# A change to a kernel

A Trainium2 kernel in Tile. Each change is traced through the code before it is run; then its result is given, and at the end why.

## The inputs

From the reference program:

~~~python
kernel_name = 'mk_adj_resnorm_d2_adj_256_fabafa'
def setup_inputs(seed: int = 0):
    np.random.seed(seed)
    _w = jnp.asarray
    def _rec_inputs():
        import jax
        import jax.numpy as jnp
        _gk = jax.random.key(seed)
        x = -0.0002928 + 1 * jax.random.normal(jax.random.fold_in(_gk, 1), (16, 1024, 256), jnp.float32)
        _a = jax.random.bernoulli(jax.random.fold_in(_gk, 2), 0.03125, (1024, 1024))
        _a = jnp.logical_or(_a, jnp.swapaxes(_a, -1, -2))
        _a = jnp.logical_or(_a, jnp.eye(1024, dtype=bool))
        _af = _a.astype(jnp.float32)
        _af = _af * jax.random.uniform(jax.random.fold_in(_gk, 3), (1024, 1024), jnp.float32, 0.05, 5.06092)
        adj = _af
        return x, adj
    x, adj = _rec_inputs()
    def _L0_gnn_setup():
        import jax, jax.numpy as jnp
        import numpy as np
        HEADS = 4
        key = jax.random.key(seed)
        k1, k2, k3 = jax.random.split(key, 3)
        B, N, C = (16, 1024, 256)
        x = jax.random.normal(k1, (B, N, C), dtype=jnp.float32)
        para = jnp.ones((1, C, 32, 32), dtype=jnp.float32)
        adj = jax.random.normal(k2, (N, N), dtype=jnp.float32)
        kv_w = jax.random.normal(k3, (C, 2 * C), dtype=jnp.float32) * 0.02
        return {'x': x, 'para': para, 'adj': adj, 'kv_w': kv_w}
    _L0_gnn_all = _L0_gnn_setup()
    _L0_gnn_in = {k: v for k, v in _L0_gnn_all.items() if k in ('para', 'kv_w', )}
    del _L0_gnn_all
    def _L1_gnn_setup():
        import jax, jax.numpy as jnp
        import numpy as np
        EPS = 1e-05
        def _batchnorm(x, gamma, beta):
            mu = jnp.mean(x, axis=0)
            var = jnp.var(x, axis=0)
            return (x - mu) * jax.lax.rsqrt(var + EPS) * gamma + beta
        key = jax.random.key(seed)
        ks = jax.random.split(key, 4)
        b, n, d, h, o = (32, 2048, 256, 512, 256)
        features = jax.random.normal(ks[0], (b, n, d), dtype=jnp.float32)
        A = jax.random.uniform(ks[1], (n, n), dtype=jnp.float32)
        lim1 = float(np.sqrt(6.0 / (d + h)))
        W1 = jax.random.uniform(ks[2], (h, d), minval=-lim1, maxval=lim1, dtype=jnp.float32)
        b1 = jnp.zeros((h,), jnp.float32)
        lim2 = float(np.sqrt(6.0 / (h + o)))
        W2 = jax.random.uniform(ks[3], (o, h), minval=-lim2, maxval=lim2, dtype=jnp.float32)
        b2 = jnp.zeros((o,), jnp.float32)
        g1 = jnp.ones((h,), jnp.float32)
        be1 = jnp.zeros((h,), jnp.float32)
        g2 = jnp.ones((o,), jnp.float32)
        be2 = jnp.zeros((o,), jnp.float32)
        return {'features': features, 'A': A, 'W1': W1, 'b1': b1, 'g1': g1, 'be1': be1, 'W2': W2, 'b2': b2, 'g2': g2, 'be2': be2}
    _L1_gnn_all = _L1_gnn_setup()
    _L1_gnn_in = {k: v for k, v in _L1_gnn_all.items() if k in ('W1', 'b1', 'g1', 'be1', 'W2', 'b2', 'g2', 'be2', )}
    del _L1_gnn_all
    return {
        "x": x,
        "adj": adj,
        "L0_gnn_para": _L0_gnn_in["para"],
        "L0_gnn_kv_w": _L0_gnn_in["kv_w"],
        "L1_gnn_W1": _L1_gnn_in["W1"],
        "L1_gnn_b1": _L1_gnn_in["b1"],
        "L1_gnn_g1": _L1_gnn_in["g1"],
        "L1_gnn_be1": _L1_gnn_in["be1"],
        "L1_gnn_W2": _L1_gnn_in["W2"],
        "L1_gnn_b2": _L1_gnn_in["b2"],
        "L1_gnn_g2": _L1_gnn_in["g2"],
        "L1_gnn_be2": _L1_gnn_in["be2"],
    }
~~~

## The kernel

This version passes the check below. Parts that the changes do not touch are left out, as marked.

~~~python
from contextlib import ExitStack
import numpy as np
import concourse.bass as bass
import concourse.tile as tile
from concourse import mybir
from concourse.masks import make_identity
from concourse._compat import with_exitstack
F32 = mybir.dt.float32
I32 = mybir.dt.int32
AF = mybir.ActivationFunctionType
ALU = mybir.AluOpType
AX = mybir.AxisListType
PSUM = bass.MemoryType.PSUM
DRAM = bass.MemoryType.DRAM
P = 128
HALF = 512
# ... lines 17 to 35 left out
):
    nc = tc.nc
    B, N, C = x.shape
    H = 4
    D = C // H
    NCH = N // P
# ... lines 42 to 45 left out
    const = ctx.enter_context(tc.tile_pool(name="g_const", bufs=1))
# ... lines 47 to 50 left out
    ps_o = ctx.enter_context(tc.tile_pool(name="g_ps_o", bufs=2, space=PSUM))
    def tile_s(name):
        return ps_s.tile([P, N], F32, tag="s", name=name)
    def tile_t(name):
        return ps_t.tile([P, HALF], F32, tag="t", name=name)
    def tile_o(name):
        return ps_o.tile([P, D], F32, tag="o", name=name)
    x1_d = [dram.tile([P, NCH, C], F32, tag=f"x1_{b}", name=f"x1_{b}") for b in range(B)]
    h_d = [dram.tile([P, HC, N], F32, tag=f"h_{b}", name=f"h_{b}") for b in range(B)]
    ident = const.tile([P, P], F32, name="ident")
    make_identity(nc, ident)
    mean_w = const.tile([P, P], F32, name="mean_w")
    nc.gpsimd.memset(mean_w, 1.0 / C)
    ones = const.tile([P, 1], F32, name="ones")
    nc.gpsimd.memset(ones, 1.0)
    mhalf = const.tile([P, NCH], F32, name="mhalf")
    nc.gpsimd.memset(mhalf, -0.5)
    def rsqrt(dst, src, eps):
        n = dst.shape[1]
        if eps:
            nc.gpsimd.tensor_scalar(dst, src, eps, None, ALU.add)
            src = dst
        nc.gpsimd.tensor_tensor(dst, src, mhalf[:, :n], ALU.pow)
    def layernorm(t, name):
# ... lines 75 to 81 left out
        for n in range(NCH):
            nc.vector.tensor_scalar(
                t[:, n, :], t[:, n, :], mv[:, n, 0:1], rstd[:, n : n + 1], ALU.subtract, ALU.mult
            )
    cols = {}
    def load_columns():
# ... lines 88 to 90 left out
        ):
            cols[name] = const.tile([P, k], F32, name=f"col_{name}")
            nc.gpsimd.dma_start(cols[name], src.rearrange("(k p) -> p k", p=P))
    w1T = const.tile([P, CC, FH], F32, name="w1T")
    w2T = const.tile([P, HC, C], F32, name="w2T")
# ... lines 96 to 98 left out
    with (
        tc.tile_pool(name="g_l0c", bufs=1) as l0c,
        tc.tile_pool(name="g_xp", bufs=3) as xp,
        tc.tile_pool(name="g_xTp", bufs=2) as xTp,
        tc.tile_pool(name="g_crp", bufs=1) as crp,
        tc.tile_pool(name="g_wgp", bufs=NCH) as wgp,
        tc.tile_pool(name="g_qkv", bufs=2) as qkv,
        tc.tile_pool(name="g_pp", bufs=3) as pp,
        tc.tile_pool(name="g_ptp", bufs=3) as ptp,
    ):
# ... lines 109 to 120 left out
        def prologue(b):
# ... lines 122 to 126 left out
            def begin():
                s["xT"] = xTp.tile([P, CC, N], F32, tag="xT", name=f"xT_{b}")
                csum = small.tile([P, NCH], F32, tag="csum", name=f"csum_{b}")
                nc.vector.tensor_reduce(csum, xt, AX.X, ALU.add)
                s["ncol"] = small.tile([P, NCH], F32, tag="ncol", name=f"ncol_{b}")
                nc.vector.tensor_scalar(s["ncol"], csum, -1.0 / C, None, ALU.mult)
            def transpose_x(c, half):
# ... lines 134 to 138 left out
                nc.vector.tensor_copy(s["xT"][:, c, half * HALF : (half + 1) * HALF], pt)
            def row_means():
                ps = tile_s(f"pcr_{b}")
                for half in range(2):
                    hs = slice(half * HALF, (half + 1) * HALF)
# ... lines 144 to 149 left out
            def weights(n):
# ... lines 151 to 153 left out
                nc.vector.scalar_tensor_tensor(
                    w, w, 1.0, adj_s[:, n, :], op0=ALU.subtract, op1=ALU.mult
                )
                s["wg", n] = w
            def graph_mm(c, part):
# ... lines 159 to 163 left out
                for n in range(4 * part, 4 * part + 4):
                    for half in range(2):
                        hs = slice(half * HALF, (half + 1) * HALF)
# ... lines 167 to 170 left out
                if part == 1:
                    q = s["qT"][:, c, :]
                    nc.vector.scalar_tensor_tensor(
                        q, ps, -scale, para_s[:, c, :], op0=ALU.mult, op1=ALU.mult
                    )
                    nc.scalar.activation(q, q, AF.Relu)
            def keys(kc):
# ... lines 178 to 180 left out
                for c in range(CC):
                    for half in range(2):
                        hs = slice(half * HALF, (half + 1) * HALF)
# ... lines 184 to 219 left out
        def scores(i):
# ... lines 221 to 224 left out
            for half in range(2):
                hs = slice(half * HALF, (half + 1) * HALF)
# ... lines 227 to 232 left out
            p = pp.tile([P, N], F32, tag="p", name=f"p_{i}")
# ... lines 234 to 254 left out
        def outputs(i):
            b, h, n = units[i]
            s, a = st[b], A.pop(i)
# ... lines 258 to 263 left out
            xs = s["x"][:, n, hs]
            nc.vector.scalar_tensor_tensor(xs, po, a["rden"], xs, op0=ALU.mult, op1=ALU.add)
# ... lines 266 to 274 left out
        for i in range(len(units)):
# ... lines 276 to 284 left out
            if pending:
                f, a = pending.pop(0)
# ... lines 287 to 301 left out
    bn1_st = const.tile([P, HC, 2 * B, 6], F32, name="bn1_st")
    bn2_st = const.tile([P, CC, 2 * B, 6], F32, name="bn2_st")
    with (
        tc.tile_pool(name="g_wl", bufs=1) as wl,
        tc.tile_pool(name="g_ah", bufs=1) as ah,
        tc.tile_pool(name="g_x1p", bufs=3) as x1p,
        tc.tile_pool(name="g_aggp", bufs=2) as aggp,
        tc.tile_pool(name="g_hp", bufs=2) as hp,
    ):
# ... lines 311 to 316 left out
        scr = ah.tile([P, P], F32, name="scr")
        ahT = ah.tile([P, NCH, N], F32, name="ahT")
        for n in range(NCH):
            blk = adj_s[:, n, n * P : (n + 1) * P]
            nc.vector.tensor_add(blk, blk, ident)
            nc.vector.scalar_tensor_tensor(
                scr, blk, 1.0, ident, op0=ALU.mult, op1=ALU.mult, accum_out=diag[:, n : n + 1]
            )
            nc.vector.tensor_reduce(rows[:, n : n + 1], adj_s[:, n, :], AX.X, ALU.add)
# ... lines 326 to 335 left out
        for n in range(NCH):
            nc.vector.tensor_scalar(adj_s[:, n, :], adj_s[:, n, :], dinv[:, n : n + 1], None, ALU.mult)
        for m in range(NCH):
            for half in range(2):
# ... lines 340 to 344 left out
                nc.vector.tensor_scalar(
                    ahT[:, m, half * HALF : (half + 1) * HALF], pt, dinv[:, m : m + 1], None, ALU.mult
                )
        agg = {}
        def aggregate(b):
# ... lines 350 to 352 left out
            for c in range(CC):
                ps = tile_s(f"pagg_{b}_{c}")
                for m in range(NCH):
                    for half in range(2):
                        hs = slice(half * HALF, (half + 1) * HALF)
# ... lines 358 to 363 left out
        def linear1(b):
            t = agg.pop(b)
            ht = hp.tile([P, HC, N], F32, tag="h", name=f"hw_{b}")
            for k in range(HC):
                ps = tile_s(f"ph_{b}_{k}")
                for c in range(CC):
                    for half in range(2):
                        hs = slice(half * HALF, (half + 1) * HALF)
# ... lines 372 to 376 left out
                for half in range(2):
                    nc.vector.bn_stats(
                        bn1_st[:, k, 2 * b + half, :], ht[:, k, half * HALF : (half + 1) * HALF]
# ... lines 380 to 387 left out
    def batchnorm_coeffs(stats, gamma, k, name):
        mv = const.tile([P, k, 2], F32, name=f"{name}_mv")
        sg = const.tile([P, k], F32, name=f"{name}_sg")
# ... lines 391 to 395 left out
    with tc.tile_pool(name="g_o2p", bufs=1) as o2p:
# ... lines 397 to 399 left out
        with tc.tile_pool(name="g_hl", bufs=3) as hl:
            mv1, sg1 = batchnorm_coeffs(bn1_st, cols["g1"], HC, "bn1")
            for b in range(B):
                ht = hl.tile([P, HC, N], F32, tag="hl", name=f"hl_{b}")
                nc.sync.dma_start(ht, h_d[b])
                for k in range(HC):
                    nc.vector.tensor_scalar(
                        ht[:, k, :], ht[:, k, :], mv1[:, k, 0:1], sg1[:, k : k + 1],
                        ALU.subtract, ALU.mult,
# ... lines 409 to 412 left out
                for c in range(CC):
                    ps = tile_s(f"po2_{b}_{c}")
                    for k in range(HC):
                        for half in range(2):
                            hs = slice(half * HALF, (half + 1) * HALF)
# ... lines 418 to 424 left out
                    for half in range(2):
                        nc.vector.bn_stats(
                            bn2_st[:, c, 2 * b + half, :],
                            o2T[b][:, c, half * HALF : (half + 1) * HALF],
                        )
        with tc.tile_pool(name="g_fin", bufs=4) as fin:
            mv2, sg2 = batchnorm_coeffs(bn2_st, cols["g2"], CC, "bn2")
            for b in range(B):
                xt = fin.tile([P, NCH, C], F32, tag="xf", name=f"xf_{b}")
                nc.sync.dma_start(xt, x1_d[b])
                for c in range(CC):
                    o = o2T[b][:, c, :]
                    nc.vector.tensor_scalar(
                        o, o, mv2[:, c, 0:1], sg2[:, c : c + 1], ALU.subtract, ALU.mult
                    )
                    nc.scalar.activation(o, o, AF.Identity, bias=cols["be2"][:, c : c + 1])
                for pair in range(NCH // 2):
# ... lines 442 to 449 left out
                    xs = xt[:, 2 * pair : 2 * pair + 2, :].rearrange("p n c -> p (n c)")
                    nc.vector.tensor_add(xs, pt, xs)
# ... lines 452 to 471 left out
):
    nc = tc.nc
    B, N, C = x.shape
    H = 4
    D = C // H
    NCH = N // P
# ... lines 478 to 481 left out
    const = ctx.enter_context(tc.tile_pool(name="const", bufs=1))
# ... lines 483 to 493 left out
    def tile_t(name):
        return psum["t"].tile([P, HALF], F32, tag="t", name=name)
    def tile_o(name):
        return psum["o"].tile([P, HALF], F32, tag="o", name=name)
# ... lines 498 to 500 left out
    den_d = [dram.tile([H, HALF], F32, tag=f"den_{g}", name=f"den_{g}") for g in range(2 * B)]
    h_d = [dram.tile([P, HC, N], F32, tag=f"h_{b}", name=f"h_{b}") for b in range(B)]
    SQ = 32
    NQ = P // SQ
    o_d = [
        dram.tile([NQ, SQ, HALF // SQ, SQ], F32, tag=f"o_{g}", name=f"o_{g}")
        for g in range(2 * B * H // 2)
    ]
    ident = const.tile([P, P], F32, name="ident")
    make_identity(nc, ident)
    ones = const.tile([P, D], F32, name="ones")
    nc.gpsimd.memset(ones, 1.0)
    mhalf = const.tile([P, NCH], F32, name="mhalf")
    nc.gpsimd.memset(mhalf, -0.5)
    def rsqrt(dst, src, eps):
        n = dst.shape[1]
        if eps:
            nc.gpsimd.tensor_scalar(dst, src, eps, None, ALU.add)
            src = dst
        nc.gpsimd.tensor_tensor(dst, src, mhalf[:, :n], ALU.pow)
    def layernorm(t, name):
# ... lines 522 to 528 left out
        for n in range(NCH):
            nc.vector.tensor_scalar(
                t[:, n, :], t[:, n, :], mv[:, n, 0:1], rstd[:, n : n + 1], ALU.subtract, ALU.mult
            )
    def layernorm_steps(t, name):
# ... lines 534 to 537 left out
        def statistics(ns=range(NCH)):
# ... lines 539 to 544 left out
            nc.gpsimd.tensor_tensor(nmr, mv[:, :, 0], rstd, ALU.mult)
            nc.gpsimd.tensor_scalar(nmr, nmr, -1.0, None, ALU.mult)
        def apply(ns=range(NCH)):
            for n in ns:
                nc.scalar.activation(
                    t[:, n, :], t[:, n, :], AF.Identity,
                    bias=nmr[:, n : n + 1], scale=rstd[:, n : n + 1],
                )
        return statistics, apply
    def products(name, bank, out, mm, temps, bias):
        t = {}
        def add(dst, ps, src, b):
            if b is None:
                nc.vector.tensor_add(dst, ps, src)
            else:
                nc.vector.scalar_tensor_tensor(dst, ps, b, src, op0=ALU.add, op1=ALU.add)
        up, low = bias or (None, None)
        def p1():
            t["a"] = bank(f"a_{name}")
            mm(1, t["a"], True)
            t["p1"] = temps("p1", name)
            nc.scalar.copy(t["p1"], t["a"])
        def p6():
            t["b"] = bank(f"b_{name}")
            mm(6, t["b"], True)
            t["u2"] = temps("u2", name)
            add(t["u2"], t["b"], t["p1"], up)
        def p2():
            mm(2, t["a"], False)
            if up is None:
                nc.scalar.copy(out[0], t["a"])
            else:
                nc.scalar.activation(out[0], t["a"], AF.Identity, bias=up)
        def p7():
            mm(7, t["b"], False)
            t["u3"] = temps("u3", name)
            add(t["u3"], t["b"], t["p1"], low)
        def p5():
            t["c"] = bank(f"c_{name}")
            mm(5, t["c"], True)
            nc.vector.tensor_add(out[3], t["c"], t["u3"])
        def p4():
            mm(4, t["b"], False)
            add(out[2], t["b"], t["p1"], low)
        def p3():
            mm(3, t["c"], False)
            nc.vector.tensor_add(out[1], t["c"], t["u2"])
        return [p1, p6, p2, p7, p5, p4, p3]
    def left_sums(eng, S, a11, a12, a21, a22):
        eng.tensor_tensor(S[0], a21, a22, ALU.add)
        eng.tensor_tensor(S[1], S[0], a11, ALU.subtract)
        eng.tensor_tensor(S[2], a11, a21, ALU.subtract)
        eng.tensor_tensor(S[3], a12, S[1], ALU.subtract)
    def right_sums(eng, T, b11, b12, b21, b22):
        eng.tensor_tensor(T[0], b12, b11, ALU.subtract)
        eng.tensor_tensor(T[1], b22, T[0], ALU.subtract)
        eng.tensor_tensor(T[2], b22, b12, ALU.subtract)
        eng.tensor_tensor(T[3], b21, T[1], ALU.subtract)
    H0, H1 = slice(0, HALF), slice(HALF, N)
    C0, C1 = slice(0, P), slice(P, C)
    M0, M1 = slice(0, NCH // 2), slice(NCH // 2, NCH)
    cols = {}
    def load_columns():
        for name, src, k in (
            ("b1", b1, HC), ("g1", g1, HC), ("be1", be1, HC),
            ("b2", b2, CC), ("g2", g2, CC), ("be2", be2, CC),
        ):
            cols[name] = const.tile([P, k], F32, name=f"col_{name}")
            nc.gpsimd.dma_start(cols[name], src.rearrange("(k p) -> p k", p=P))
    pap = ctx.enter_context(tc.tile_pool(name="pap", bufs=1))
    xp = ctx.enter_context(tc.tile_pool(name="xp", bufs=3))
    graph = ExitStack()
    crp = graph.enter_context(tc.tile_pool(name="crp", bufs=1))
    wgp = graph.enter_context(tc.tile_pool(name="wgp", bufs=NCH))
    adjp = graph.enter_context(tc.tile_pool(name="adjp", bufs=1))
    xTp = graph.enter_context(tc.tile_pool(name="xTp", bufs=1))
    ncol = const.tile([P, 2, SQ], F32, name="ncol")
    nc.gpsimd.memset(ncol[:, 0], 0.0)
    r_all = const.tile([P, B * H, 4, 2], F32, name="r_all")
    with (
# ... lines 625 to 633 stand in the diff
        adj_s = adjp.tile([P, NCH, N], F32, tag="adj", name="adj_s")
        para_s = pap.tile([P, CC, N], F32, tag="pa", name="para_s")
        kvw_s = l0c.tile([P, CC, 2 * C], F32, name="kvw_s")
        st = {}
        def load_x(b):
            t = xp.tile([P, NCH, C], F32, tag="x", name=f"x_{b}")
            src = x[b].rearrange("(n p) c -> p n c", p=P)
            if b == 0:
                for n in range(0, NCH, 4):
                    nc.sync.dma_start(t[:, n : n + 4, :], src[:, n : n + 4, :])
            else:
                nc.sync.dma_start(t, src)
            st[b] = {"x": t}
        def load_squares(b, c):
            xs = st[b]["xS", c] = xsp.tile([P, N // SQ, SQ], F32, tag="xS", name=f"xS_{b}_{c}")
            src = x[b].rearrange("(j k) (c q i) -> c q k j i", k=SQ, q=NQ, i=SQ)
            for q in range(NQ):
                nc.sync.dma_start(xs[q * SQ : (q + 1) * SQ], src[c, q])
        load_x(0)
        nc.sync.dma_start(kvw_s, kv_w.rearrange("(c p) k -> p c k", p=P))
        adj_src = adj.rearrange("(n p) m -> p n m", p=P)
        nc.sync.dma_start(adj_s[:, :2, :], adj_src[:, :2, :])
        load_columns()
        def load_rest():
            for n in range(2, NCH, 2):
                nc.sync.dma_start(adj_s[:, n : n + 2, :], adj_src[:, n : n + 2, :])
                if n == 2:
                    load_x(1)
            nc.sync.dma_start(para_s, para.rearrange("o (c p) i j -> p (o c) (i j)", p=P))
        def column_to_row(row_d):
            nc.vector.transpose(ncol[:, 1], ncol[:, 0])
            dst = row_d.rearrange("o (n q i) -> q (o n) i", q=NQ, i=SQ)
            for q in range(NQ):
                nc.sync.dma_start(dst[q], ncol[q * SQ : q * SQ + NCH, 1])
        def prologue(b):
            s = st[b]
            xt = s["x"]
            first, steps, side = [], [], []
            def step(f, *a):
                steps.append((f, a))
            def begin():
                csum = small.tile([P, NCH], F32, tag="csum", name=f"csum_{b}")
                nc.vector.tensor_reduce(csum, xt, AX.X, ALU.add)
                s["ccol"] = small.tile([P, NCH], F32, tag="ccol", name=f"ccol_{b}")
                nc.vector.tensor_scalar(s["ccol"], csum, 1.0 / C, None, ALU.mult)
                nc.vector.tensor_scalar(ncol[:, 0, :NCH], csum, -1.0 / C, None, ALU.mult)
                column_to_row(c_d[b])
                pool, tag = (crp, "crow") if b else (accp, "acc")
                s["crow"] = pool.tile([P, N], F32, tag=tag, name=f"crow_{b}")
                nc.sync.dma_start(s["crow"], c_d[b][0].partition_broadcast(P))
            def transpose_x(c, half):
                if c == 0 and half == 0:
                    s["xT"] = xTp.tile([P, CC, N], F32, tag="xT", name=f"xT_{b}")
                pt = tile_t(f"pxT_{b}_{c}_{half}")
                for j in range(4):
                    nc.tensor.transpose(
                        pt[:, j * P : (j + 1) * P], xt[:, 4 * half + j, c * P : (c + 1) * P], ident
                    )
                nc.scalar.copy(s["xT"][:, c, half * HALF : (half + 1) * HALF], pt)
            def transpose_squares(c):
                if c == 0:
                    s["xT"] = xTp.tile([P, CC, N], F32, tag="xT", name=f"xT_{b}")
                nc.vector.transpose(
                    s["xT"][:, c, :], s["xS", c].rearrange("p j i -> p (j i)")
                )
            def weights_abs(n):
                w = wgp.tile([P, N], F32, tag="wg", name=f"wg_{b}_{n}")
                nc.scalar.activation(w, s["crow"], AF.Abs, bias=s["ccol"][:, n : n + 1])
                s["wg", n] = w
            def weights_tanh(n):
                w = s["wg", n]
                nc.scalar.activation(w, w, AF.Tanh, scale=0.5)
            def weights_adj(n):
                w = s["wg", n]
                nc.vector.scalar_tensor_tensor(
                    w, w, 1.0, adj_s[:, n, :], op0=ALU.subtract, op1=ALU.mult
                )
            A11, A12 = xt[:, M0, C0], xt[:, M1, C0]
            A21, A22 = xt[:, M0, C1], xt[:, M1, C1]
            def lo(i, hs):
# ... lines 714 to 717 left out
            def left_first():
                s["S"] = xsp.tile([P, 2, NCH // 2, P], F32, tag="xS", name=f"S_{b}")
                s2, s4 = s["S"][:, 0], s["S"][:, 1]
                nc.vector.tensor_tensor(s2, A21, A22, ALU.add)
# ... lines 722 to 725 left out
            def left_last():
                nc.vector.tensor_tensor(s["S"][:, 0], A21, A22, ALU.add)
# ... lines 728 to 795 left out
            def queries(c, hs, ps):
                q = s["qT"][:, c, hs]
                nc.vector.scalar_tensor_tensor(
                    q, ps, -scale, para_s[:, c, hs], op0=ALU.mult, op1=ALU.mult
# ... lines 800 to 808 left out
                        nc.tensor.matmul(
                            s["pg"][2 * c + half], xt[:, n, c * P : (c + 1) * P], s["wg", n][:, hs],
                            start=(n == 0), stop=(n == NCH - 1),
                        )
                if n == NCH - 1:
                    for c in range(CC):
                        for half, hs in enumerate((H0, H1)):
                            queries(c, hs, s["pg"][2 * c + half])
            def keys(kc, half):
                if kc == 0 and half == 0:
                    s["kT"] = qkv.tile([P, CC, N], F32, tag="kT", name=f"kT_{b}")
                ps = tile_t(f"pk_{b}_{kc}_{half}")
                hs = slice(half * HALF, (half + 1) * HALF)
                for c in range(CC):
                    nc.tensor.matmul(
                        ps, kvw_s[:, c, kc * P : (kc + 1) * P], s["xT"][:, c, hs],
                        start=(c == 0), stop=(c == CC - 1),
                    )
                nc.scalar.copy(s["kT"][:, kc, hs], ps)
            def values(pair):
                if pair == 0:
                    s["v"] = qkv.tile([P, NCH, C], F32, tag="v", name=f"v_{b}")
                pt = tile_t(f"pv_{b}_{pair}")
                for j in range(2):
                    n = 2 * pair + j
                    for c in range(CC):
                        nc.tensor.matmul(
                            pt[:, j * C : (j + 1) * C], s["xT"][:, c, n * P : (n + 1) * P],
                            kvw_s[:, c, C : 2 * C], start=(c == 0), stop=(c == CC - 1),
                        )
                copy = nc.scalar.copy if pair % 2 and b else nc.vector.tensor_copy
                copy(s["v"][:, 2 * pair : 2 * pair + 2, :].rearrange("p n c -> p (n c)"), pt)
            if b == 0:
                for i in range(2 * CC):
                    first.append((transpose_x, (i % 2, i // 2)))
                first.append((begin, ()))
            else:
                first.append((begin, ()))
                first += [(transpose_squares, (c,)) for c in range(CC)]
            for i in range(4):
                step(values, i)
                step(keys, i // 2, i % 2)
            for n in range(NCH if b == 0 else 0):
                step(graph_first, n)
            if b < 2:
                for n in range(NCH):
                    side.append((weights_abs, (n,)))
                    side.append((weights_tanh, (n,)))
                    if n:
                        side.append((weights_adj, (n - 1,)))
                side.append((weights_adj, (NCH - 1,)))
            else:
                a, t, j = weights_abs, weights_tanh, weights_adj
                side += [(f, (n,)) for f, n in (
                    (a, 0), (t, 0), (j, 0), (a, 1), (t, 1), (j, 1), (a, 2), (t, 2),
                    (a, 3), (t, 3), (j, 2), (a, 4), (t, 4), (a, 5), (j, 3), (t, 5),
                    (j, 4), (a, 6), (t, 6), (j, 5), (a, 7), (t, 7), (j, 6), (j, 7),
                )]
            if b:
                s["graph"] = dict(
                    left=left_first, right=right, p=(first_three, p6, last_three),
                )
            return first, steps, side
        PAIRS = H // 2
        units = [
            (b, pr, qh, m) for b in range(B) for pr in range(PAIRS) for qh in range(2)
            for m in range(NCH)
        ]
        PER = PAIRS * 2 * NCH
        A = {}
        G = {}
        def scores(i):
            b, pr, qh, m = units[i]
            qT, kT = st[b]["qT"], st[b]["kT"]
            ps = tile_s(f"ps_{i}")
            for kh in range(2):
                for hd in range(2):
                    r = slice(hd * D, (hd + 1) * D)
                    ks = slice(m * P + kh * D, m * P + (kh + 1) * D)
                    nc.tensor.matmul(
# ... lines 889 to 895 stand in the diff
            b, pr, qh, m = units[i]
            s, p = st[b], A.pop(i)
            if m == 0:
                G[b, pr, qh] = {
                    "po": [tile_o(f"po_{i}_{kh}") for kh in range(2)],
                    "acc": accp.tile([P, N], F32, tag="acc", name=f"acc_{i}"),
                }
            g = G[b, pr, qh]
            for hd in range(2):
                h = 2 * pr + hd
                for kh in range(2):
                    r = slice(kh * D, (kh + 1) * D)
                    nc.tensor.matmul(
                        g["po"][kh][hd * D : (hd + 1) * D, :], s["v"][r, m, h * D : (h + 1) * D],
                        p[r, hd * HALF : (hd + 1) * HALF], start=(m == 0), stop=(m == NCH - 1),
                    )
            def sums():
                if m == 0:
# ... lines 914 to 926 stand in the diff
                    squares(b, pr, qh)
            if i == len(units) - 1:
                for k in (1, 2):
                    scale_adjacency(k)
                sums()
        def squares(b, pr, qh):
            k = (b * PAIRS + pr) * 2 + qh
            oS = osp.tile([P, HALF], F32, tag="oS", name=f"oS_{k}")
            nc.vector.transpose(oS, G[b, pr, qh]["oT"])
            nc.sync.dma_start(o_d[k].rearrange("q i j d -> (q i) (j d)"), oS)
            rows_of.append((squares_to_rows, (b, pr, qh)))
        def squares_to_rows(b, pr, qh):
            g = G[b, pr, qh]
            k = (b * PAIRS + pr) * 2 + qh
            g["o"] = op.tile([P, 4, NQ, SQ], F32, tag="o", name=f"o_{k}")
            src = o_d[k].rearrange("q i (n m) d -> m i n q d", m=NQ)
            for m in range(NQ):
                nc.sync.dma_start(g["o"][m * SQ : (m + 1) * SQ], src[m])
        def normalise(b, pr):
            k = b * PAIRS + pr
            last = k == B * PAIRS - 1
            den = tile_s("den_last")[:, H0] if last else tile_t(f"den_{k}")
            for i in range(4):
                nc.tensor.matmul(
                    den[i * 32 : (i + 1) * 32, :], ones[:, :32],
                    G[b, pr, i // 2]["acc"][:, (i % 2) * HALF : (i % 2 + 1) * HALF],
                    start=True, stop=True,
                )
            row = rdp.tile([P, HALF], F32, tag="drow", name=f"drow_{k}")
            nc.scalar.copy(row, den)
            for i in range(4):
                nc.sync.dma_start(den_d[k][i : i + 1, :], row[i * 32 : i * 32 + 1, :])
            for qh in range(2):
                col = small.tile([P, 4, 2], F32, tag="dcol", name=f"dcol_{k}_{qh}")
                for hd in range(2):
                    i = 2 * qh + hd
                    nc.sync.dma_start(
                        col[:, :, hd], den_d[k][i : i + 1, :].rearrange("o (n p) -> p (o n)", p=P)
                    )
                G[b, pr, qh]["col"] = col
        def residual(b, pr, qh):
            g, s = G.pop((b, pr, qh)), st[b]
            k = (b * PAIRS + pr) * 2 + qh
            nc.vector.reciprocal(r_all[:, k], g["col"])
            r = r_all[:, k].unsqueeze(3).to_broadcast([P, 4, 2, D])
            xs = s["x"][:, 4 * qh : 4 * qh + 4, pr * P : (pr + 1) * P]
# ... lines 973 to 980 stand in the diff
                nc.tensor.transpose(
                    pt[:, j * P : (j + 1) * P], g["oT"][:, j * P : (j + 1) * P], ident
                )
            o = op.tile([P, 4, 2, D], F32, tag="o", name=f"o_{k}")
            nc.vector.tensor_mul(
                o, pt.rearrange("p (n h d) -> p n h d", h=2, d=D), r
            )
            nc.gpsimd.tensor_tensor(xs, xs, o.rearrange("p n h d -> p n (h d)"), ALU.add)
        def statistics_x1(b, ns=range(NCH)):
            if 0 in ns:
                st[b]["ln"] = layernorm_steps(st[b]["x"], f"l0_{b}")
            st[b]["ln"][0](ns)
        def finish_x1(b, ns=range(NCH)):
            st[b]["ln"][1](ns)
            if NCH - 1 in ns:
                nc.gpsimd.dma_start(x1_d[b], st.pop(b)["x"])
        def run(fs, k):
            for f, a in fs[:k]:
                f(*a)
            del fs[:k]
        aht = {}
# ... lines 1002 to 1008 stand in the diff
            wl["w2"] = t[:, 1, :].rearrange("p (r c) -> p r c", c=FH)
            nc.sync.dma_start(wl["w1"], W1.rearrange("(r p) c -> p r c", p=P))
            nc.sync.dma_start(wl["w2"], W2.rearrange("(r p) c -> p r c", p=P))
        def transpose_weights(part):
            if part == 0:
                t = pap.tile([P, CC, N], F32, tag="pa", name="w12T")
                wl["w1T"] = t[:, 0, :].rearrange("p (c f) -> p c f", f=FH)
                wl["w2T"] = t[:, 1, :].rearrange("p (k c) -> p k c", c=C)
                for c in range(CC):
                    pt = tile_t(f"pw1_{c}")
                    for r in range(HC):
                        nc.tensor.transpose(
                            pt[:, r * P : (r + 1) * P], wl["w1"][:, r, c * P : (c + 1) * P], ident
                        )
                    nc.scalar.copy(wl["w1T"][:, c, :], pt)
                return
            for pair in range(HC // 2):
                pt = tile_t(f"pw2_{pair}")
                for j in range(2):
                    k = 2 * pair + j
                    for r in range(CC):
                        nc.tensor.transpose(
                            pt[:, j * C + r * P : j * C + (r + 1) * P],
                            wl["w2"][:, r, k * P : (k + 1) * P], ident,
                        )
                nc.scalar.copy(
# ... lines 1035 to 1040 stand in the diff
                    op0=ALU.mult, op1=ALU.mult, accum_out=diag[:, n : n + 1],
                )
        def adjacency_rows(n):
            nc.scalar.activation(
                adj_s[:, n, :], adj_s[:, n, :], AF.Identity, accum_out=rows[:, n : n + 1]
            )
        def load_adjacency_squares(m):
            pool, tag = ((xsp, "xS") if m % 2 else (crp, "crow"))
            aht["S", m] = pool.tile([P, N // SQ, SQ], F32, tag=tag, name=f"aS_{m}")
            src = adj.rearrange("(j k) (c q i) -> c q k j i", k=SQ, q=NQ, i=SQ)
            for q in range(NQ):
                nc.sync.dma_start(aht["S", m][q * SQ : (q + 1) * SQ], src[m, q])
        def transpose_adjacency(m):
            aht[m] = wgp.tile([P, N], F32, tag="wg", name=f"ahT_{m}")
            nc.vector.transpose(aht[m], aht.pop(("S", m)).rearrange("p j i -> p (j i)"))
        def adjacency_columns(m):
            nc.scalar.activation(
                aht[m], aht[m], AF.Identity, accum_out=colsum[:, m : m + 1]
            )
        def degrees():
            nc.vector.tensor_add(deg, colsum, rows)
            nc.vector.tensor_sub(deg, deg, diag)
            nc.vector.tensor_scalar(deg, deg, 1.0, None, ALU.add)
            rsqrt(dinv, deg, 0.0)
        def row_of_degrees():
            column_to_row(dinv_d)
            aht["row"] = crp.tile([P, N], F32, tag="crow", name="dinv_row")
            nc.sync.dma_start(aht["row"], dinv_d[0].partition_broadcast(P))
        def add_identity():
            for m in range(NCH):
                blk = aht[m][:, m * P : (m + 1) * P]
                nc.gpsimd.tensor_tensor(blk, blk, ident, ALU.add)
        def scale_adjacency(m):
            nc.vector.scalar_tensor_tensor(
                aht[m], aht[m], dinv[:, m : m + 1], aht["row"], op0=ALU.mult, op1=ALU.mult
            )
        def adjacency_sums(i):
            if i == 0:
                aht["T"] = adjp.tile([P, 4, NCH // 2, HALF], F32, tag="adj", name="aT")
            lo, hi = aht[i], aht[i + NCH // 2]
            right_sums(
                nc.vector, [aht["T"][:, q, i, :] for q in range(4)],
                lo[:, H0], lo[:, H1], hi[:, H0], hi[:, H1],
            )
        x1l = {}
        def load_x1l(b):
            x1l[b] = xp.tile([P, NCH, C], F32, tag="x", name=f"x1l_{b}")
            nc.sync.dma_start(x1l[b], x1_d[b])
        agg = {}
        def aggregate_first(m):
            if m == 0:
                agg[0] = xTp.tile([P, CC, N], F32, tag="xT", name="agg_0")
                agg["ps"] = [[tile(f"pagg_{i}") for i in range(2)] for tile in (tile_o, tile_t)]
            for c in (1, 0):
                for half, hs in enumerate((H0, H1)):
                    nc.tensor.matmul(
                        agg["ps"][c][half], x1l[0][:, m, c * P : (c + 1) * P], aht[m][:, hs],
                        start=(m == 0), stop=(m == NCH - 1),
                    )
            if m == NCH - 1:
                for c in (1, 0):
                    for half, hs in enumerate((H0, H1)):
                        nc.scalar.copy(agg[0][:, c, hs], agg["ps"][c][half])
        BURST = 2
        bursts = [range(i, i + BURST) for i in range(0, len(units), BURST)]
        PERB = PER // BURST
        with tc.manual_schedule(
            engines={
                mybir.EngineType.PE, mybir.EngineType.Activation, mybir.EngineType.DVE,
                mybir.EngineType.SP,
            }
        ):
            first, steps, side = prologue(0)
            run(first, 5)
            load_rest()
            next_first, next_steps, next_side = prologue(1)
            for i in range(8):
                run(steps, 1)
                if i > 3:
                    run(side, 2)
# ... lines 1121 to 1172 left out
            for j in range(len(bursts)):
# ... lines 1174 to 1185 left out
                if b == B - 1:
# ... lines 1187 to 1189 left out
                    elif u in (2, 13):
                        run(full, 2)
                    elif u == 8:
                        run(sums, 1)
                    elif u == 3:
                        late.clear()
                elif u == 0:
# ... lines 1197 to 1204 left out
                elif u == 4:
# ... lines 1206 to 1219 left out
                elif u < 4:
# ... lines 1221 to 1225 left out
                elif u == 5:
                    run(next_first, 1)
                elif u > 8:
# ... lines 1229 to 1245 left out
            for m in range(NCH):
# ... lines 1247 to 1249 left out
                elif m < 4:
                    adjacency_sums(m - 1)
                elif m == 4:
# ... lines 1253 to 1259 left out
            x_last = st.pop(B - 1)["x"]
# ... lines 1261 to 1264 left out
    def batchnorm(stats, gamma, beta, k, name, eng=nc.gpsimd):
        mv = const.tile([P, k, 2], F32, name=f"{name}_mv")
        sg = const.tile([P, k], F32, name=f"{name}_sg")
        sh = const.tile([P, k], F32, name=f"{name}_sh")
        def coefficients(j):
            g, s = sg[:, j : j + 1], sh[:, j : j + 1]
            nc.vector.bn_aggr(mv[:, j, :], stats[:, j].rearrange("p a s -> p (a s)"))
            eng.tensor_scalar(g, mv[:, j, 1:2], EPS, None, ALU.add)
            rsqrt(g, g, 0.0)
            eng.tensor_tensor(g, g, gamma[:, j : j + 1], ALU.mult)
            eng.tensor_tensor(s, mv[:, j, 0:1], g, ALU.mult)
# ... lines 1276 to 1283 left out
    with (
        tc.tile_pool(name="ps8", bufs=8, space=PSUM) as ps8,
        tc.tile_pool(name="strt", bufs=1) as strt,
        tc.tile_pool(name="strs", bufs=2) as strs,
        tc.tile_pool(name="aggp", bufs=1) as aggp,
        tc.tile_pool(name="hp", bufs=2) as hp,
    ):
        def bank(name):
            return ps8.tile([P, HALF], F32, tag="bank", name=name)
        def temps(k):
            return lambda key, name: strt.tile([P, HALF], F32, tag=f"{key}{k}", name=f"{key}_{name}")
# ... lines 1295 to 1327 left out
        def linear1(b):
            t = agg.pop(b)
            ht = hp.tile([P, HC, N], F32, tag="h", name=f"hw_{b}")
            tT = strs.tile([P, 4, HALF], F32, tag="tT", name=f"tT_{b}")
# ... lines 1332 to 1361 left out
        top = const.tile([P, 2], F32, name="top")
# ... lines 1363 to 1367 left out
        def denominators_good():
            pgood = bank("pgood")
            nc.tensor.matmul(pgood[0:1, 0:2], ones[:, 0:1], top, start=True, stop=True)
            good = const.tile([1, 1], F32, name="good")
            nc.vector.tensor_reduce(good, pgood[0:1, 0:2], AX.X, ALU.add)
            goodi = const.tile([1, 1], I32, name="goodi")
            nc.vector.tensor_copy(goodi, good)
            nc.gpsimd.dma_start(good_d, goodi)
        def run_linear(steps, k):
            while steps and k:
                name = steps[0].__name__
                steps.pop(0)()
                k -= name.startswith("p")
            while steps and not steps[0].__name__.startswith("p"):
                steps.pop(0)()
# ... lines 1383 to 1388 left out
        for b in range(1, B):
# ... lines 1390 to 1392 left out
            elif b == B - 1:
# ... lines 1394 to 1420 left out
        t = agg.pop(B - 1)
# ... lines 1422 to 1443 left out
    with tc.tile_pool(name="hl", bufs=4) as hl, tc.tile_pool(name="o2p", bufs=1) as o2p:
# ... lines 1445 to 1467 left out
        def second_sum(b, i):
            return o2T[B - 1][:, b % 2, i * HALF : (i + 1) * HALF]
# ... lines 1470 to 1479 left out
        def linear2_seven(b):
            X = parts[b]
            hs_of.pop(b)
# ... lines 1483 to 1506 left out
        def statistics2(b, i):
            c, half = i // 2, i % 2
            nc.vector.bn_stats(
                bn2_st[:, c, 2 * b + half, :], o2T[b][:, c, half * HALF : (half + 1) * HALF]
# ... lines 1511 to 1513 left out
        for b in range(B):
# ... lines 1515 to 1553 left out
            h = hs_of.pop(b)
# ... lines 1555 to 1573 left out
            for c in range(CC):
# ... lines 1575 to 1587 left out
                else:
                    nc.vector.tensor_scalar(
                        o2T[b][:, c, :], pss[c], cols["b2"][:, c : c + 1], None, ALU.add
# ... lines 1591 to 1597 left out
        with (
            tc.tile_pool(name="ps_held", bufs=3, space=PSUM) as ps_held,
            tc.tile_pool(name="ps_sum", bufs=2, space=PSUM) as ps_sum,
        ):
# ... lines 1602 to 1611 left out
            def add_x1(b, pair):
                if b not in held:
                    held[b] = ps_held.tile([P, N], F32, tag="held", name=f"held_{b}")
                nc.tensor.matmul(
                    held[b][:, (pair - 2) * HALF : (pair - 1) * HALF], ident,
# ... lines 1617 to 1619 left out
            def residual2(b):
# ... lines 1621 to 1623 left out
                for pair in range(2):
                    pt = ps_sum.tile([P, HALF], F32, tag="sum", name=f"pf_{b}_{pair}")
# ... lines 1626 to 1632 left out
                    xs = xt[:, 2 * pair : 2 * pair + 2, :].rearrange("p n c -> p (n c)")
                    nc.vector.tensor_add(xs, pt, xs)
# ... lines 1635 to 1638 left out
                for pair in range(2, 4):
                    if b:
                        add_x1(b, pair)
                    pt = held[b][:, (pair - 2) * HALF : (pair - 1) * HALF]
# ... lines 1643 to 1656 left out
            def coefficients(b, st, ns, pool):
# ... lines 1658 to 1660 left out
                pool.tensor_tensor(nmr, me, mo, ALU.add)
                pool.tensor_tensor(dif, me, mo, ALU.subtract)
                pool.tensor_tensor(var, qe, qo, ALU.add)
                pool.tensor_scalar(var, var, 1.0 / C, EPS, ALU.mult, ALU.add)
                pool.tensor_tensor(dif, dif, dif, ALU.mult)
                pool.tensor_scalar(dif, dif, 0.25, None, ALU.mult)
                pool.tensor_tensor(var, var, dif, ALU.add)
                rsqrt(rstd, var, 0.0)
                nc.gpsimd.tensor_tensor(nmr, nmr, rstd, ALU.mult)
                nc.gpsimd.tensor_scalar(nmr, nmr, -0.5, None, ALU.mult)
                return w[:, 0], w[:, 1]
            def finish(b, *coeffs):
                xt, hx = xf.pop(b), held.pop(b)
                y = o2T[b].rearrange("p c n -> p (c n)").rearrange("p (n c) -> p n c", c=C)
                last = b == B - 1
                for n in (0, 1, 2, 3) if last else (0, 1):
                    rstd, nmr = coeffs[n // 4]
                    nc.vector.tensor_scalar(
                        y[:, n, :], xt[:, n, :], rstd[:, n : n + 1], nmr[:, n : n + 1],
                        ALU.mult, ALU.add,
# ... lines 1681 to 1691 left out
                elif b >= B - 4:
# ... lines 1693 to 1704 left out
            for b in range(B):
# ... lines 1706 to 1710 left out
                if b:
                    finish(b - 1, *coeffs.pop(b - 1))
            finish(B - 1, *coeffs.pop(B - 1))
    manual.close()
def kernel_body(tc: tile.TileContext, *args):
    with tc.tile_pool(name="flag", bufs=1, space=DRAM) as flag:
# ... lines 1717 to 1745 left out
~~~

## The check

Each version is built for the chip and then run in the instruction-level simulator with its race detector on. The run must end, and the outputs must be finite and agree with the reference within bounds. A version can fail by a data race, a semaphore race, a deadlock, NaN or inf, wrong values, a read of memory that it has not written, or a refusal by the build. The simulator fills memory that was never written with NaN and refuses most reads of bytes that still belong to an earlier tile. Tile gives a tile its slot at its first write; tiles of one tag take their slots in the order in which the code first writes them, while other ready work may be reordered; a deadlock over slots is found when the kernel is built. The race detector takes semaphore waits and drains, with what follows from them, as order. Queue order serves between TensorE's matmuls and transposes, except in the row-tile case below; on another engine it does not order a compute instruction's write after an earlier compute instruction's read, whatever the distance. It also counts as data races, when nothing orders them, two engines on one PSUM bank and 32-partition quadrant, reads included; two matmuls from different row tiles of one tiling mode into one bank and quadrant; and two Pool instructions in which different Q7 cores both read or both write the same 16 partitions, the cores being counted from each operand's start partition. A wait on an engine's compute instruction covers its earlier compute instructions. Most reads of SBUF or PSUM bytes last written under another tensor's name are refused, padding included.

## Change 1, to the kernel above

~~~diff
--- before.py
+++ after.py
@@ -625,9 +625,11 @@
         tc.tile_pool(name="l0c", bufs=1) as l0c,
         tc.tile_pool(name="qkv", bufs=2) as qkv,
         tc.tile_pool(name="pp", bufs=4) as pp,
+        tc.tile_pool(name="ppb", bufs=1) as ppb,
         tc.tile_pool(name="accp", bufs=2) as accp,
         tc.tile_pool(name="rdp", bufs=1) as rdp,
         tc.tile_pool(name="op", bufs=2) as op,
+        tc.tile_pool(name="otp", bufs=1) as otp,
         tc.tile_pool(name="osp", bufs=1) as osp,
         tc.tile_pool(name="xsp", bufs=1) as xsp,
     ):
@@ -889,7 +891,8 @@
                         ps[kh * D : (kh + 1) * D, hd * HALF : (hd + 1) * HALF], kT[r, pr, ks],
                         qT[r, pr, qh * HALF : (qh + 1) * HALF], start=True, stop=True,
                     )
-            p = pp.tile([P, N], F32, tag="p", name=f"p_{i}")
+            pool, tag = (ppb, "pb") if m == 2 else (pp, "p")
+            p = pool.tile([P, N], F32, tag=tag, name=f"p_{i}")
             nc.scalar.activation(p, ps, AF.Exp)
             A[i] = p
         def outputs(i):
@@ -914,13 +917,21 @@
                     g["p0"] = p
                 elif m == 1:
                     nc.vector.tensor_add(g["acc"], g.pop("p0"), p)
+                elif m == 2:
+                    g["pb"] = p
+                elif m in (4, 5):
+                    nc.gpsimd.dma_start(g["pb"], p, accum_op=ALU.add)
                 else:
                     nc.vector.tensor_add(g["acc"], g["acc"], p)
+                if m == NCH - 1:
+                    nc.vector.tensor_add(g["acc"], g["acc"], g.pop("pb"))
             if i < len(units) - 1:
                 sums()
             if m == NCH - 1:
                 k = (b * PAIRS + pr) * 2 + qh
-                g["oT"] = op.tile([P, HALF], F32, tag="oT", name=f"oT_{k}")
+                very_last = k == 4 * B - 1
+                pool, tag = (op, "o") if very_last else (otp, "oT")
+                g["oT"] = pool.tile([P, HALF], F32, tag=tag, name=f"oT_{k}")
                 nc.scalar.copy(g["oT"], g["po"][0])
                 nc.vector.tensor_add(g["oT"], g["po"][1], g["oT"])
                 if (b, pr) != (B - 1, PAIRS - 1):
@@ -973,8 +984,8 @@
             if (b, pr) != (B - 1, PAIRS - 1):
                 o = g["o"].rearrange("p n q d -> p n (q d)")
                 oh = o.rearrange("p n (h d) -> p n h d", d=D)
-                nc.gpsimd.tensor_tensor(oh, oh, r, ALU.mult)
-                nc.gpsimd.tensor_tensor(xs, xs, o, ALU.add)
+                nc.vector.tensor_tensor(oh, oh, r, ALU.mult)
+                nc.gpsimd.dma_start(xs, o, accum_op=ALU.add)
                 return
             pt = tile_s(f"poT_{k}")[:, H0]
             for j in range(4):
@@ -1002,7 +1013,6 @@
         wl = {}
         dg = const.tile([P, 7, NCH], F32, name="dg")
         rows, diag, colsum, deg, dinv = dg[:, 0], dg[:, 1], dg[:, 2], dg[:, 4], ncol[:, 0, :NCH]
-        scr = const.tile([P, P], F32, name="scr")
         def load_weights():
             t = xTp.tile([P, CC, N], F32, tag="xT", name="wl")
             wl["w1"] = t[:, 0, :].rearrange("p (r c) -> p r c", c=C)
@@ -1035,6 +1045,7 @@
                     wl["w2T"][:, 2 * pair : 2 * pair + 2, :].rearrange("p k c -> p (k c)"), pt
                 )
         def adjacency_diagonal():
+            scr = rdp.tile([P, P], F32, tag="drow", name="scr")
             for n in range(NCH):
                 nc.vector.scalar_tensor_tensor(
                     scr, adj_s[:, n, n * P : (n + 1) * P], 1.0, ident,
~~~

### Trace

1. The diff, in order.
 - Two pools of one buffer are added: `ppb` (tag "pb", `[P, N]` F32, 4096 B per partition) and `otp` (tag "oT", 2048 B).
 - `scores`: the exp of `m == 2` goes to "pb" instead of "p".
 - `sums`: m = 2 keeps the tile, m = 4 and 5 become accumulating DMAs from the Pool queue into it, and m = 7 adds it to `acc`.
 - `oT` moves to `otp`, except that the last one takes tag "o" of `op`.
 - `residual`: the multiply moves from Pool to VectorE, and the add into `xs` becomes an accumulating DMA.
 - `scr` moves from `const` to tag "drow" of `rdp`.

2. Arithmetic of one group, m = 0..7.
 - m=0 sets `g["p0"]`. m=1 writes `acc = p0 + p1`. m=2 sets `g["pb"] = p`. m=3 reaches the `else` and adds p3.
 - m=4 and m=5 do `dma_start(g["pb"], p, accum_op=ALU.add)`, so pb = p2+p4+p5.
 - m=6 adds p6. m=7 adds p7, and then `g.pop("pb")` is added.
 - Each of the eight tiles is counted once. Only the rounding order differs, so wrong denominators are ruled out.

3. Does the accumulation spoil the value product of m=2? The matmul in `outputs` reads `p[r, hd * HALF : (hd + 1) * HALF]`, and at m=2 that p is the pb tile.
 - `outputs(2)` emits that matmul before `outputs(4)` emits the first DMA. The DMA writes the same tile, so it is a write after a read that Tile tracks, and it waits on TensorE.
 - The matmul therefore sees p2 alone.

4. Can the two accumulations lose an addition? The Trainium skill's DMA page says an accumulate holds nothing between its read and its write, and that a wait on the earlier DMA's semaphore is needed.
 - Queue order would not do. However, both DMAs name the same tile as destination, so Tile records a write after a write and emits the wait on completion.
 - The same tracking puts exp(2) before DMA 4, and DMA 5 before the VectorE add of m=7. Nothing here is inside a critical section that would switch the tracking off.

5. Legality of the accumulating DMAs. The skill's DMA page ties accumulate to SWDGE, and both are issued as `nc.gpsimd.dma_start`.
 - All operands are F32, so there is no cast. Shapes are `[128, 1024]` on both sides, and for the residual `[128, 4, 128]` on both sides.
 - Partitions are dim 0, no destination element is named twice, and no PSUM is touched.

6. Slot of "pb". Group 0 writes it at unit 2, and group 1 at unit 10. The slot frees after the VectorE add in `sums` of unit 7.
 - Could exp(10), in order on ScalarE, wait on something that waits on ScalarE later? The add of unit 7 needs p7 (an earlier exp), `acc`, and DMAs 4 and 5. Those need p4, p5 and the value matmul of m=2, all from earlier exps.
 - In `outputs(7)` the call `if i < len(units) - 1: sums()` stands before the `oT` copy, so the add does not queue behind that copy.
 - The burst loop's call order is left out, but even if scores(10) were issued ahead of outputs(7), these dependencies point backwards only.
 - For the last group the sums come after `scale_adjacency(k)`, and no later group asks for pb. The close covers the printed lines.

7. Slots of "p". Per group seven units, m = 0, 1, 3..7, use four buffers. Tiles 4 and 5 are now held until their DMA has read them.
 - Exp of a later unit waits for that DMA, and the DMA waits only on older work. The Pool queue is not among the manual engines, so the scheduler places its instructions as they become ready. The result is delay rather than a cycle.

8. Slot of "oT". For k=0..61, `squares` runs directly after the adds, and its transpose is the last reader, so oT_{k+1} can take the single slot.
 - For the last pair `squares` is skipped, so oT_62 stays live until `residual(15, 1, 0)`. Would oT_63 then be stuck?
 - `very_last` tests k == 4*16-1 = 63, and the last k is (15*2+1)*2+1 = 63. oT_63 therefore goes to `op`.

9. Tag "o" with two buffers, both shapes 2048 B. The end of the sequence is o_60, o_61, oT_63, o_62, o_63.
 - oT_63 needs o_60 gone, that is, the residual of (15, 0, 0). The lines that queue that residual are left out; its data come from pair 0, done 16 units earlier.
 - o_62 takes o_61's slot. o_63's first write is the multiply that follows the TensorE transposes of oT_63, its last readers, so a slot is free by then.
 - If `residual(15, 0, 0)` were placed after the last output, the wait would be a cycle. Nothing printed puts it there.

10. `residual` on VectorE. `oh` is `[P,4,2,64]`, and `r` is a broadcast of `r_all[:, k]`. The kept branch already gives VectorE the same shape in `nc.vector.tensor_mul(o, pt..., r)`.
 - Both inputs start at partition 0, so there is no quadrant mismatch.
 - `reciprocal` writes `r_all` just before on the same engine. The skill's VectorE page warns that the drain does not make such a read safe, but Tile emits the dependency for the tile.
 - The squares' DMAs into `g["o"]` are waited on as well.

11. The DMA into `xs`. Earlier readers of the x tile (transposes, graph products) and later users (`layernorm_steps`, the store to `x1_d`) access the same tile, so each is ordered through Tile.
 - Different (pr, qh) slices are disjoint in bytes. The o slot frees at the DMA's completion.

12. `scr` as "drow", 512 B in a 2048 B slot. Its first write waits for the SP DMAs that read the previous row, and a later `row` waits for the eight diagonal writes.
 - `scr` is write-only and `accum_out` goes to `diag`, so no foreign bytes are read. `row` is fully rewritten by `nc.scalar.copy(row, den)` before its reads.
 - `adjacency_diagonal` is traced by calls in left-out lines, so its place is unseen.

13. Space: +4096 (pb) +2048 (otp) −4096 (two oT buffers) −512 (scr) = +1536 B per partition.
 - The pool contents in left-out lines (the qT tile, `small`, the statistics) keep the total from being formed. The growth is small, but it is a residual risk of a refused build.

14. Weighing. No printed line gives a certain fault. The riskiest new accesses are the two accumulations into `g["pb"]`, and they close through the shared tile name and Tile's completion waits. Left over are the unseen space margin and the unseen placing of the residual calls around oT_63. The forecast is a pass.

Verdict before the run: it passes the check (chance of passing: 77 in 100).

### Result

The version passed the check. It also gave the right result on a Trainium2 chip.

## Why change 1 passed

A near version deadlocked:

~~~text
DeadlockException: Deadlock detected!
Tile x1l_1_11327 (needed by I-11328, InstDMACopy from kernel.py::1099) is waiting for a slot of tag 'x' of pool 'xp' (bufs=3); all of that tag's slots are held by x1l_0_10983, x_14_8996, x_15_9683.
Tile oT_62_11215 (needed by I-11216, InstTensorCopy from kernel.py::935) is waiting for a slot of tag 'o' of pool 'op' (bufs=2); all of that tag's slots are held by o_60_10953, o_61_11098.
Tile po_504_0_11244 (needed by I-11247, InstMatmult from kernel.py::911) is waiting for a slot of tag 'o' of pool 'ps_o' (bufs=2); all of that tag's slots are held by po_496_0_11086, po_496_1_11087.
[cut]
~~~

From that version to this one:

~~~diff
--- before.py
+++ after.py
@@ -930,6 +930,6 @@
             if m == NCH - 1:
                 k = (b * PAIRS + pr) * 2 + qh
-                first_of_last = k == 4 * B - 2
-                pool, tag = (op, "o") if first_of_last else (otp, "oT")
+                very_last = k == 4 * B - 1
+                pool, tag = (op, "o") if very_last else (otp, "oT")
                 g["oT"] = pool.tile([P, HALF], F32, tag=tag, name=f"oT_{k}")
                 nc.scalar.copy(g["oT"], g["po"][0])
~~~

The easiest place to break is the lifetime of the final `oT` tiles. `squares` is skipped for the last pair, so oT_62 stays live until its `residual` transposes it. oT_63 therefore needs a second slot, and `otp` has one buffer.

`very_last = k == 4 * B - 1` keeps it right. With B = 16 it picks k = 63, written at unit 511, while oT_62 (unit 503) takes the free slot of `otp`.

The near version tested `k == 4 * B - 2`, so oT_62 asked tag "o" of `op` at unit 503. The message shows both slots held by o_60 and o_61, whose residuals had not released them. The ScalarE copy of po_496_0 into oT_62 could not start, so po_496_0 and po_496_1 stayed in `ps_o`, and po_504_0, the first tile of group 63, waited for them. The x1l_1 wait is likely downstream. The lines that queue the calls that release o_60 and o_61 are not printed; likely the calls come after unit 503 in code order and before unit 511.

The deciding rule comes from the stated Tile behaviour: a tile takes its slot at its first write, in code order within a tag; and here `tc.manual_schedule` also keeps VectorE in code order, so that the residual's multiply cannot run ahead of the add into oT_62. Asking eight units later finds a slot released.

The accumulations into `g["pb"]` are sound: they are issued from GpSimd, as the DMA page requires, and Tile orders accesses to one tile.

The trace in hindsight. The forecast was right. Steps 8 and 9 decided it: they saw that oT_62 outlives its group, that `very_last` moves oT_63 to `op`, and that o_60 must be released first. Recounted: k = 62 ends at unit 503, k = 63 at 511, pair 0 of the last batch at 495, which is 16 before 511; space is 4096 + 2048 − 4096 − 512 = +1536 B.

Step 9 rested on the unseen placing of `residual(15, 0, 0)`, step 12 on that of `adjacency_diagonal`, and step 13 on unseen pool contents. The pass settles all three for this build: no slot cycle, no foreign read, and the space fits. The chip's right result was reported separately.

To carry over. When a tag is cut to one buffer and one tile is redirected to another pool's tag, find which tile outlives its turn and check, at the redirected tile's first write in code order, that a holder of that other tag has already been released.
